# A change to a kernel

A Trainium2 kernel in Tile for eight cores. Each change is traced through the code before it is run; then its result is given, and at the end why.

## The inputs

From the reference program:

~~~python
kernel_name = 'mk_early_fusion_d1_tok_img768_r4_27a20b'
~~~

The reference program's inputs, by name, type and shape, before any split over the cores:

~~~text
x: bfloat16 [16, 3, 112, 112]
txt: bfloat16 [16, 128, 192]
L0_tok_W: bfloat16 [768, 192]
L0_tok_b: bfloat16 [192]
L0_tok_cls_token: bfloat16 [1, 1, 192]
L0_attn_w_qkv: bfloat16 [576, 192]
L0_attn_b_qkv: bfloat16 [576]
L0_attn_w_out: bfloat16 [192, 192]
L0_attn_b_out: bfloat16 [192]
L0_ffn_router_w: bfloat16 [8, 192]
L0_ffn_probe_w: bfloat16 [24, 192]
L0_ffn_router_emb: bfloat16 [8, 24]
L0_ffn_fatigue: bfloat16 [8]
L0_ffn_energy: bfloat16 [8]
L0_ffn_w_fast1: bfloat16 [8, 192, 768]
L0_ffn_w_slow1: bfloat16 [8, 192, 768]
L0_ffn_h_fast1: bfloat16 [8, 192, 768]
L0_ffn_m_gate1: bfloat16 [8]
L0_ffn_b1: bfloat16 [8, 768]
L0_ffn_w_fast2: bfloat16 [8, 768, 192]
L0_ffn_w_slow2: bfloat16 [8, 768, 192]
L0_ffn_h_fast2: bfloat16 [8, 768, 192]
L0_ffn_m_gate2: bfloat16 [8]
L0_ffn_b2: bfloat16 [8, 192]
~~~

## The kernel

This version passes the check below.

~~~python
import itertools
from concourse import bass, mybir
from concourse.libnrt import PhysicalAddress
from concourse.masks import make_identity
from concourse.replica_groups import get_dma_mask_from_physical, logical_to_physical_core_id
F32 = mybir.dt.float32
BF = mybir.dt.bfloat16
FH = mybir.dt.float16
U32 = mybir.dt.uint32
I32 = mybir.dt.int32
ET = mybir.EngineType
AF = mybir.ActivationFunctionType
ALU = mybir.AluOpType
AX = mybir.AxisListType
ALL = ("core_a", "core_b", "hbm")
GROUPS = [list(range(8))]
E_DIM = 192
NH = 12
def input_shard_spec():
    spec = {"x": (ALL, None, None, None), "txt": (ALL, None, None)}
    for n in ("w_fast1", "w_slow1", "h_fast1", "w_fast2", "w_slow2", "h_fast2"):
        spec["L0_ffn_" + n] = (ALL, None, None)
    spec["L0_ffn_m_gate1"] = (ALL,)
    spec["L0_ffn_m_gate2"] = (ALL,)
    spec["L0_ffn_b1"] = (ALL, None)
    return spec
def kernel(tc, ins, outs):
    nc = tc.nc
    out = outs[0]
    V, S, P, T, SY = nc.vector, nc.scalar, nc.gpsimd, nc.tensor, nc.sync
    g = lambda n: ins["L0_ffn_" + n]
    KP = lambda a: 96 + a
    seg = lambda ap: ap.rearrange("p (s c) -> p s c", c=206)[:, :, 0:178]
    with (
        tc.sbuf_pool(name="sb", bufs=1) as sb,
        tc.sbuf_pool(name="hp", bufs=1) as hp,
    ):
        def ld(eng, shape, src, name):
            t = sb.tile(shape, BF, name=name)
            eng.dma_start(out=t[:], in_=src)
            return t
        tile = lambda shape, dt, name: sb.tile(shape, dt, name=name)
        xs = tile([48, 157, 16], BF, "xs")
        h0t = tile([128, 2, E_DIM], BF, "h0t")
        wtok = tile([48, 16, E_DIM], BF, "wtok")
        wqkv = tile([72, 8, E_DIM], BF, "wqkv")
        wout = tile([96, 2, E_DIM + 1], BF, "wout")
        tokb = tile([1, E_DIM], BF, "tokb")
        clsv = tile([1, E_DIM], BF, "clsv")
        brow = tile([97, 576], BF, "brow")
        enf = tile([1, 16], BF, "enf")
        wf1, hf1, ws1 = [tile([97, 2, 768], BF, n) for n in ("wf1", "hf1", "ws1")]
        wf2, hf2, ws2 = [tile([128, 6, E_DIM], BF, n) for n in ("wf2", "hf2", "ws2")]
        rw = tile([8, E_DIM], BF, "rw")
        pw = tile([24, E_DIM], BF, "pw")
        emb = tile([8, 24], BF, "emb")
        b2 = tile([8, E_DIM], BF, "b2")
        mg = tile([128, 2], BF, "mg")
        mg32 = tile([128, 2], F32, "mg32")
        ident = tile([128, 128], FH, "ident")
        identb = tile([128, 128], BF, "identb")
        identp = tile([128, 128], FH, "identp")
        indp = tile([1, 128], BF, "indp")
        indc = tile([1, 128], BF, "indc")
        nhalf = tile([128, 3], F32, "nhalf")
        w1m = tile([128, 2, 768], BF, "w1m")
        w2m = tile([128, 6, E_DIM], BF, "w2m")
        w1all = tile([128, 8, 2, 768], BF, "w1all")
        w2all = tile([128, 8, 6, E_DIM], BF, "w2all")
        xT = tile([97, 2, 412], FH, "xT")
        h0T = tile([96, 2, 3, 128], FH, "h0T")
        oT = tile([97, 2, 3, 128], FH, "oT")
        qT = tile([128, 3, 412], FH, "qT")
        kT = tile([128, 3, 412], FH, "kT")
        qa = tile([128, 3, 384], FH, "qa")
        wqT = tile([97, 2, 2, NH, 32], FH, "wqT")
        wvT = tile([97, 2, E_DIM], FH, "wvT")
        woT = tile([97, 2, E_DIM], FH, "woT")
        msp = tile([128, 3, 3, 4, 32], FH, "msp")
        vT = tile([128, 2, NH, 17], FH, "vT")
        vP = tile([128, 2, NH, 17], FH, "vP")
        pT02 = tile([128, NH, 2, 178], FH, "pT02")
        pT1 = tile([128, NH, 206], FH, "pT1")
        pf02 = pT02[:].rearrange("p h i q -> p (h i q)")
        iot = tile([128, 3, 8], F32, "iot")
        iotf = tile([128, 768], FH, "iotf")
        ones = tile([128, 128], BF, "ones")
        tri = tile([128, 128], BF, "tri")
        x2b = tile([128, 3, 256], BF, "x2b")
        ysb2 = [tile([128, 2, 512], BF, f"yb{i}") for i in range(2)]
        ysort = tile([128, 2, 1080], BF, "ysort")
        evp = tile([64, 8, 2, E_DIM], BF, "evp")
        evt = tile([128, 8, 2, E_DIM], BF, "evt")
        wrN = tile([96, 2, 40], FH, "wrN")
        wz = tile([97, 2, 40], FH, "wz")
        bias = tile([128, 8], F32, "bias")
        h0q = tile([128, E_DIM], FH, "h0q")
        xw = xs[:, 1:157, :].rearrange("p (i t) x -> p i (t x)", i=2)[:, :, 0:784].rearrange("p i (h w) -> p i h w", h=7)
        def ld(eng, t, src):
            eng.dma_start(out=t, in_=src)
        def loads():
            V.memset(xs[:, 0:1, :], 0.0)
            V.memset(xs[:, 50:79, :], 0.0)
            for s in range(2):
                ld(P, h0t[64 * s : 64 * s + 64, :, :], ins["txt"].rearrange("i (p s) e -> s p i e", s=2)[s])
            ld(S, wtok[:], ins["L0_tok_W"].rearrange("(p x) e -> p x e", p=48))
            for c in range(3):
                for i in range(2):
                    ld((SY, P if c == 2 else S)[i], xw[16 * c : 16 * c + 16, i],
                       ins["x"][i, c, :, :].rearrange("(hp py) w -> py hp w", py=16))
            ld(SY, wqkv[:], ins["L0_attn_w_qkv"].rearrange("(p t) e -> p t e", t=8))
            ld(SY, brow[96:97, 0:576], ins["L0_attn_b_qkv"][:].unsqueeze(0))
            for t, n in ((wf1, "w_fast1"), (hf1, "h_fast1"), (ws1, "w_slow1")):
                ld(SY, t[0:96, :, :], g(n)[0, :, :].rearrange("(p a) f -> p a f", a=2))
            ld(SY, wf1[96:97, 1, :], g("b1")[:, :])
            for t, n in ((wf2, "w_fast2"), (hf2, "h_fast2"), (ws2, "w_slow2")):
                ld(SY, t[:], g(n)[0, :, :].rearrange("(p m) c -> p m c", m=6))
            ld(SY, wout[:, :, 0:E_DIM], ins["L0_attn_w_out"].rearrange("(p t) e -> p t e", t=2))
            ld(SY, wout[:, :, E_DIM : E_DIM + 1], ins["L0_attn_b_out"].rearrange("(p t) -> p t", t=2).unsqueeze(2))
            ld(SY, rw[:], g("router_w")[:, :])
            ld(SY, pw[:], g("probe_w")[:, :])
            ld(SY, emb[:], g("router_emb")[:, :])
            ld(SY, b2[:], g("b2")[:, :])
            ld(SY, enf[:, 0:8], g("energy")[:].unsqueeze(0))
            ld(SY, enf[:, 8:16], g("fatigue")[:].unsqueeze(0))
        def constants():
            make_identity(nc, ident[:])
            ld(P, tokb[:], ins["L0_tok_b"][:].unsqueeze(0))
            ld(P, clsv[:], ins["L0_tok_cls_token"][0, :, :])
            for i in range(2):
                ld(P, mg[:, i : i + 1], g(f"m_gate{i + 1}")[:].unsqueeze(0).to_broadcast([128, 1]))
            P.memset(nhalf[:], -0.5)
            P.memset(indp[:], 0.0)
            P.memset(indp[:, 1:50], 1.0)
            P.memset(indp[:, 79:128], 1.0)
            P.memset(indc[:], 0.0)
            P.memset(indc[:, 0:1], 1.0)
            P.memset(indc[:, 78:79], 1.0)
            P.memset(ones[:], 1.0)
            V.memset(msp[:], 0.0)
            V.tensor_copy(identb[:], ident[:])
            V.memset(wqT[:], 0.0)
            V.memset(wqT[96:97, 1, 1, :, 16:17], 1.0)
            V.memset(xT[96:97, :, :], 1.0)
            V.memset(kT[:, :, 178:206], 0.0)
            V.memset(qT[:, :, 178:206], 0.0)
        def constants2():
            P.memset(vT[:, :, :, 16:17], 1.0)
            P.memset(vP[:], 0.0)
            P.memset(vP[0:50, 0, :, 16:17], 1.0)
            P.memset(vP[64:128, 1, :, 16:17], 1.0)
            P.memset(pT1[:, :, 0:14], 1.0)
            P.memset(pT1[:, :, 192:206], 1.0)
            P.iota(iot[:], pattern=[[0, 3], [1, 8]], base=0, channel_multiplier=0, allow_small_or_imprecise_dtypes=True)
            P.iota(iotf[:], pattern=[[1, 768]], base=1, channel_multiplier=0, allow_small_or_imprecise_dtypes=True)
            P.memset(w1m[96:128, 0, :], 0.0)
            P.memset(w1m[96:128, 1, :], 0.0)
            P.memset(t1[96:97, 1, :], 0.0)
            P.affine_select(out=tri[:], in_=ones[:], compare_op=ALU.is_ge, fill=0.0, base=0, pattern=[[1, 128]], channel_multiplier=-1)
        t1 = ws1
        t2 = ws2
        fl = lambda t: t.rearrange("p m c -> p (m c)")
        def scale2():
            S.activation(fl(t2[:]), fl(ws2[:]), AF.Copy, scale=mg32[:, 1:2])
        def add1():
            V.tensor_tensor(out=fl(wf1[0:96]), in0=fl(wf1[0:96]), in1=fl(hf1[0:96]), op=ALU.add)
        def scale1():
            V.tensor_scalar(out=fl(t1[0:96]), in0=fl(ws1[0:96]), scalar1=mg32[0:96, 0:1], scalar2=None, op0=ALU.mult)
        def merge1(a):
            src = lambda t: t[0 : 96 + a, a, :].rearrange("p (k m) -> p m k", m=6)
            P.tensor_tensor(out=w1m[0 : 96 + a, a, :].rearrange("p (m k) -> p m k", m=6), in0=src(t1), in1=src(wf1), op=ALU.add)
        def add2():
            P.tensor_tensor(out=fl(wf2[:]), in0=fl(wf2[:]), in1=fl(hf2[:]), op=ALU.add)
        def spread():
            with tc.collective(replica_groups=GROUPS, shared_outs=[w1all[:], w2all[:]], sems=2) as cc:
                s1, s2 = cc.sems
                def cast(dst, src, sem):
                    return cc.remote_dma_broadcast_einops(
                        dst[:].rearrange("p r a f -> p r (a f)"), fl(src[:]), remote_sem=sem, repeat="R p f -> S p R f")
                i1 = cast(w1all, w1m, s1)
                late_memsets()
                P.tensor_tensor(out=fl(w2m[:]), in0=fl(wf2[:]), in1=fl(t2[:]), op=ALU.add)
                i2 = cast(w2all, w2m, s2)
                cc.wait_inc(s1, i1, acquire=[w1all[:]])
                cc.wait_inc(s2, i2, acquire=[w2all[:]])
        def late_memsets():
            P.tensor_copy(identp[:].rearrange("k (s p) -> k s p", s=2), ident[:].rearrange("k (p s) -> k s p", s=2))
            P.memset(x2b[:, :, 96:128], 0.0)
            P.memset(x2b[:, :, 224:256], 0.0)
            P.memset(x2b[:, :, 224:225], 1.0)
            for i in range(2):
                P.memset(ysb2[i][:, :, 0:356], 0.0)
            P.memset(ysort[:, :, 712:768], 0.0)
            P.memset(oT[96:97, :, :, :], 1.0)
        h0p = sb.tile([128, E_DIM], F32, name="h0p")
        h0 = [h0t[:, 0, :], h0p[:], h0t[:, 1, :]]
        def ln_stats(src, name):
            st = hp.tile([128, 6], F32, name=f"st{name}")
            V.bn_stats(out=st[:], in_=src)
            mv = hp.tile([128, 2], F32, name=f"mv{name}")
            V.bn_aggr(out=mv[:], in_=st[:])
            ve = hp.tile([128, 1], F32, name=f"ve{name}")
            V.tensor_scalar(out=ve[:], in0=mv[:, 1:2], scalar1=1e-5, scalar2=None, op0=ALU.add)
            rs = hp.tile([128, 1], F32, name=f"rs{name}")
            P.tensor_tensor(out=rs[:], in0=ve[:], in1=nhalf[:, 0:1], op=ALU.pow)
            return mv, rs
        def ln_norm(src, st, name):
            xn = hp.tile([128, E_DIM], FH, name=f"xn{name}")
            V.tensor_scalar(out=xn[:], in0=src, scalar1=st[0][:, 0:1], scalar2=st[1][:], op0=ALU.subtract, op1=ALU.mult)
            return xn
        with tc.psum_pool(name="psB", bufs=3) as psB:
            ring = itertools.cycle(range(3))
            sct = lambda dt=F32, shape=None: psB.tile(shape or [128, 4, 256], dt, name=f"sc{next(ring)}", bufs=1)
            ring2 = itertools.cycle(range(2))
            smt = lambda dt, shape: psB.tile(shape, dt, name=f"so{next(ring2)}", bufs=1)
            def untranspose(pt, xn):
                for a in range(2):
                    T.transpose(pt[:, a, :], xn[:, 96 * a : 96 * a + 96], ident[:])
            with tc.manual_schedule(engines={ET.PE, ET.DVE, ET.Activation, ET.Pool, ET.SP}):
                loads()
                constants()
                idle = smt(F32, [128, 512])
                for i in range(10):
                    T.matmul(idle[:], lhsT=msp[:, 0, 0, :, :].rearrange("p j d -> p (j d)"),
                             rhs=msp[:].rearrange("p t g j d -> p (t g j d)")[:, 0:512], start=True, stop=True)
                sa = [ln_stats(h0[t], f"a{t}") for t in (0, 2)]
                xn0 = ln_norm(h0[0], sa[0], "a0")
                xn2 = ln_norm(h0[2], sa[1], "a2")
                pe_ = smt(F32, [128, 512])
                pe = pe_[:, 0:E_DIM]
                for x in range(16):
                    T.matmul(pe, lhsT=xs[:, 0:128, x], rhs=wtok[:, x, :], start=(x == 0), stop=False)
                T.matmul(pe, lhsT=indp[:], rhs=tokb[:], start=False, stop=False)
                T.matmul(pe, lhsT=indc[:], rhs=clsv[:], start=False, stop=True)
                s1 = ln_stats(pe, "a1")
                S.copy(h0p[:], pe)
                constants2()
                pt0 = smt(FH, [96, 2, 128])
                untranspose(pt0, xn0)
                V.tensor_copy(xT[0:96, :, 0:128], pt0[:])
                pwq = sct(BF, [96, 2, 1024])
                for a in range(2):
                    for t in range(8):
                        T.transpose(pwq[:, a, 72 * t : 72 * t + 72], wqkv[:, t, 96 * a : 96 * a + 96], identb[0:72, 0:72])
                pt2 = sct(FH, [96, 2, 128])
                untranspose(pt2, xn2)
                wsrc = lambda a, k: pwq[:, a, 0:576].rearrange("e (t p) -> e t p", p=72)[:, :, 24 * k : 24 * k + 24]
                wsrch = lambda a, k: wsrc(a, k).rearrange("e t (h y) -> e h y t", y=2)
                wdst = lambda a, k: wqT[0:96, a, k, :, 0:16].rearrange("e h (y t) -> e h y t", y=2)
                for a in range(2):
                    S.mul(wdst(a, 0), wsrch(a, 0), 0.25)
                S.mul(wqT[96:97, 1, 0, :, 0:16], brow[96:97, 0:192].rearrange("p (h d) -> p h d", h=NH), 0.25)
                S.copy(xT[0:96, :, 256:384], pt2[:])
                for a in range(2):
                    V.tensor_copy(wdst(a, 1), wsrch(a, 1))
                V.tensor_copy(wqT[96:97, 1, 1, :, 0:16], brow[96:97, 192:384].rearrange("p (h d) -> p h d", h=NH))
                xn1 = ln_norm(h0p[:], s1, "a1")
                pt1 = smt(FH, [96, 2, 128])
                untranspose(pt1, xn1)
                S.copy(xT[0:96, :, 128:256], pt1[:])
                pval = sct()[:, 0, 0:1]
                T.matmul(pval, lhsT=indp[:], rhs=ones[0:1, 0:1], start=True, stop=False)
                T.matmul(pval, lhsT=indc[:], rhs=ones[0:1, 0:1], start=False, stop=True)
                def raw_transpose(t):
                    src, i_, dt = (h0q[:], ident, FH) if t == 1 else (h0[t], identb, BF)
                    pt = smt(dt, [96, 2, 128])
                    for c in range(2):
                        T.transpose(pt[:, c, :], src[:, c::2], i_[:])
                    S.copy(h0T[:, :, t, :], pt[:])
                V.tensor_copy(mg32[:], mg[:])
                padv = hp.tile([128, 1], F32, name="padv")
                V.tensor_scalar(out=padv[:], in0=pval, scalar1=99.0, scalar2=-99.0, op0=ALU.mult, op1=ALU.add)
                V.tensor_scalar(out=iot[:, 1, :], in0=iot[:, 1, :], scalar1=padv[:], scalar2=None, op0=ALU.add)
                def project(gq):
                    for qk in (1, 0):
                        pp = smt(F32, [128, 512])
                        for a in range(2):
                            T.matmul(pp[:, 0:356], lhsT=wqT[0 : KP(a), a, qk, 4 * gq : 4 * gq + 4, :], rhs=seg(xT[0 : KP(a), a, :]), start=(a == 0), stop=(a == 1))
                        (V.tensor_copy if gq == 2 or gq + qk == 0 else S.copy)(seg((qT, kT)[qk][:, gq, :]), pp[:, 0:356].rearrange("p (s c) -> p s c", s=2))
                def values():
                    pv = sct()
                    for t in range(3):
                        for a in range(2):
                            T.matmul(pv[:, t, 0:192], lhsT=xT[0 : KP(a), a, 128 * t : 128 * t + 128], rhs=wvT[0 : KP(a), a, :], start=(a == 0), stop=(a == 1))
                    pvv = pv[:, :, 0:192].rearrange("p t (h d) -> p t h d", h=NH)
                    S.copy(vT[:, :, :, 0:16], pvv[:, 0:3:2])
                    S.copy(vP[0:50, 0, :, 0:16], pvv[0:50, 1])
                    S.copy(vP[64:128, 1, :, 0:16], pvv[64:128, 1])
                    V.memset(vP[64:78, 1, :, :], 0.0)
                def scores(ps, kind, gq, jp, lhs, rhs, w):
                    for i in range(2):
                        for jj in range(2):
                            j = 2 * jp + jj
                            if kind == "T":
                                c0, m, off, slot = 256 * i, 128, 0, i
                            else:
                                c0, m, off, slot = 128 + 64 * i, 64, 64 * i, 0
                            T.matmul(ps[off : off + m, 2 * jj + slot, 0:178],
                                     lhsT=lhs[32 * j : 32 * j + 32, gq, c0 : c0 + m],
                                     rhs=rhs[32 * j : 32 * j + 32, gq, 206 * i : 206 * i + 178],
                                     start=True, stop=True, tile_position=(32 * j, off))
                def maxes(gq, kind, jp):
                    ps = sct()
                    scores(ps, kind, gq, jp, qT, kT, 0)
                    js = slice(2 * jp, 2 * jp + 2)
                    pv = ps[:].rearrange("p (j t) c -> p j t c", j=2)
                    if kind == "T":
                        V.tensor_reduce(out=msp[:, 0::2, gq, js, 16].rearrange("p t j -> p j t"), in_=pv[:, :, :, 0:178], axis=AX.X, op=ALU.max, negate=True)
                    else:
                        V.tensor_reduce(out=msp[:, 1, gq, js, 16], in_=pv[:, :, 0, 0:178], axis=AX.X, op=ALU.max, negate=True)
                def fold(gq):
                    pm = smt(F32, [128, 512]) if gq < 2 else sct(F32, [128, 1024])
                    T.matmul(pm[:, 0:384], lhsT=ident[:], rhs=qT[:, gq, 0:384], start=True, stop=False)
                    for t in range(3):
                        T.matmul(pm[:, 128 * t : 128 * t + 128], lhsT=msp[:, t, gq, :, :].rearrange("p j d -> p (j d)"), rhs=ident[:], start=False, stop=(t == 2))
                    S.copy(qa[:, gq, :], pm[:, 0:384])
                def exps(gq, kind, jp):
                    ps = sct()
                    scores(ps, kind, gq, jp, kT, qa, 1)
                    pv = ps[:].rearrange("p (j t) c -> p j t c", j=2)
                    h = 4 * gq + 2 * jp
                    if kind == "T":
                        S.activation(pT02[:, h : h + 2, :, :], pv[:, :, :, 0:178], AF.Exp)
                    else:
                        S.activation(pT1[:, h : h + 2, 14:192], pv[:, :, 0, 0:178], AF.Exp)
                def av(gq, ts):
                    for t in ts:
                        for h in range(4 * gq, 4 * gq + 4):
                            hs = slice(17 * h, 17 * h + 17)
                            for i in (t // 2,) if t != 1 else (0, 1):
                                if t != 1:
                                    o_, w, q = po02[:, i, hs], 128, 50 * i
                                else:
                                    o_, w, q = po1[64 * i : 64 * i + 64, hs], 64, (-14 if i else 128)
                                c0 = (2 * h + i) * 178 + q
                                T.matmul(o_, lhsT=pf02[:, c0 : c0 + w], rhs=vT[:, i, h, :], start=True, stop=False)
                                T.matmul(o_, lhsT=pT1[:, h, 14 + q : 14 + q + w], rhs=vP[:, i, h, :], start=False, stop=True)
                sq = hp.tile([8, 24], F32, name="sq")
                nsq = hp.tile([8, 2], F32, name="nsq")
                rn = hp.tile([8, 1], F32, name="rn")
                ef = hp.tile([1, 8], F32, name="ef")
                efh = hp.tile([1, 8], FH, name="efh")
                def router_norm():
                    V.tensor_tensor(out=sq[:], in0=emb[:], in1=emb[:], op=ALU.mult)
                    V.tensor_reduce(out=nsq[:, 0:1], in_=sq[:], axis=AX.X, op=ALU.add)
                    V.tensor_scalar(out=nsq[:, 1:2], in0=nsq[:, 0:1], scalar1=1e-24, scalar2=None, op0=ALU.max)
                    P.tensor_tensor(out=rn[:], in0=nsq[:, 1:2], in1=nhalf[0:8, 0:1], op=ALU.pow)
                gn = hp.tile([8, 1], F32, name="gn")
                rwb = hp.tile([8, E_DIM], F32, name="rwb")
                rwc = hp.tile([8, E_DIM], FH, name="rwc")
                pwc = hp.tile([24, E_DIM], FH, name="pwc")
                embu = hp.tile([8, 24], FH, name="embu")
                ebT = hp.tile([24, 8], FH, name="ebT")
                cm = hp.tile([24, 2], F32, name="cm")
                def router_rows():
                    V.tensor_tensor(out=gn[:], in0=nsq[:, 0:1], in1=rn[:], op=ALU.mult)
                    V.tensor_reduce(out=cm[:, 0:1], in_=pw[:], axis=AX.X, op=ALU.add)
                    V.tensor_scalar(out=gn[:], in0=gn[:], scalar1=0.02 / E_DIM, scalar2=0.02 / E_DIM, op0=ALU.mult, op1=ALU.add)
                    V.tensor_scalar(out=cm[:, 0:1], in0=cm[:, 0:1], scalar1=-1.0 / E_DIM, scalar2=None, op0=ALU.mult)
                    V.tensor_scalar(out=rwb[:], in0=rw[:], scalar1=gn[:], scalar2=None, op0=ALU.add)
                    V.tensor_scalar(out=pwc[:], in0=pw[:], scalar1=cm[:, 0:1], scalar2=None, op0=ALU.add)
                    V.tensor_reduce(out=cm[0:8, 1:2], in_=rwb[:], axis=AX.X, op=ALU.add)
                    V.tensor_scalar(out=embu[:], in0=emb[:], scalar1=rn[:], scalar2=0.02, op0=ALU.mult, op1=ALU.mult)
                    V.tensor_scalar(out=cm[0:8, 1:2], in0=cm[0:8, 1:2], scalar1=-1.0 / E_DIM, scalar2=None, op0=ALU.mult)
                    V.tensor_tensor(out=ef[:], in0=enf[:, 0:8], in1=enf[:, 8:16], op=ALU.subtract)
                    V.tensor_scalar(out=rwc[:], in0=rwb[:], scalar1=cm[0:8, 1:2], scalar2=None, op0=ALU.add)
                    V.tensor_scalar(out=efh[:], in0=ef[:], scalar1=0.1, scalar2=None, op0=ALU.mult)
                def out_weights():
                    pw_ = smt(BF, [97, 2, 192])
                    for t in range(2):
                        for a in range(2):
                            T.transpose(pw_[0 : KP(a), t, 96 * a : 96 * a + 96], wout[:, t, 96 * a : 96 * a + KP(a)], identb[0:96, 0:96])
                    for a in range(2):
                        S.copy(woT[0 : KP(a), a, :].rearrange("e (f t) -> e t f", t=2), pw_[0 : KP(a), :, 96 * a : 96 * a + 96])
                def router_cols():
                    T.matmul(po1[0:24, 256:264], lhsT=embu[:], rhs=ident[0:8, 0:8], start=True, stop=True)
                    for t in range(2):
                        T.matmul(po1[0:96, 272 + 40 * t : 280 + 40 * t], lhsT=rwc[:, t::2], rhs=ident[0:8, 0:8], start=True, stop=True)
                        T.matmul(po1[0:96, 288 + 40 * t : 312 + 40 * t], lhsT=pwc[:, t::2], rhs=ident[0:24, 0:24], start=True, stop=True)
                    V.tensor_copy(ebT[:], po1[0:24, 256:264])
                    src = po1[0:96, 272:352].rearrange("p (t f) -> p t f", t=2)
                    V.tensor_copy(wrN[:, :, 0:8], src[:, :, 0:8])
                    V.tensor_copy(wrN[:, :, 16:40], src[:, :, 16:40])
                def router_out():
                    for t in range(2):
                        T.matmul(po1[0:96, 352 + 8 * t : 360 + 8 * t], lhsT=pwc[:, t::2], rhs=ebT[:], start=True, stop=True)
                    T.matmul(po1[:, 368:376], lhsT=ones[0:1, :], rhs=efh[:], start=True, stop=True)
                    V.tensor_copy(wrN[:, :, 8:16], po1[0:96, 352:368].rearrange("p (t f) -> p t f", t=2))
                    V.tensor_copy(bias[:], po1[:, 368:376])
                def router_through():
                    for a in range(2):
                        o_ = po1[0 : KP(a), 416 + 48 * a : 456 + 48 * a]
                        for t in range(2):
                            T.matmul(o_, lhsT=wout[:, t, 96 * a : 96 * a + KP(a)], rhs=wrN[:, t, :], start=(t == 0), stop=(t == 1))
                    for a in range(2):
                        V.tensor_copy(wz[0 : KP(a), a, :], po1[0 : KP(a), 416 + 48 * a : 456 + 48 * a])
                units = [("T", 0), ("T", 1), ("P", 0), ("P", 1)]
                project(0)
                for a in range(2):
                    S.copy(wvT[0:96, a, :].rearrange("e (p t) -> e p t", t=8), wsrc(a, 2).rearrange("e t p -> e p t"))
                S.copy(wvT[96:97, 1, :], brow[96:97, 384:576])
                def M(gq, n):
                    maxes(gq, *units[n])
                def E(gq, n):
                    exps(gq, *units[n])
                M(0, 0)
                M(0, 1)
                project(1)
                scale2()
                S.copy(h0q[:], h0p[:])
                add2()
                M(0, 2)
                raw_transpose(0)
                M(0, 3)
                raw_transpose(2)
                add1()
                M(1, 0)
                scale1()
                merge1(0)
                merge1(1)
                router_norm()
                spread()
                values()
                fold(0)
                project(2)
                M(1, 1)
                E(0, 0)
                raw_transpose(1)
                M(1, 2)
                E(0, 1)
                M(1, 3)
                E(0, 2)
                E(0, 3)
                M(2, 0)
                fold(1)
                M(2, 1)
                E(1, 0)
                out_weights()
                M(2, 2)
                E(1, 1)
                M(2, 3)
                E(1, 2)
                E(1, 3)
                fold(2)
                router_rows()
                po1 = psB.tile([128, 512], F32, name="so0", bufs=1)
                po02 = psB.tile([128, 2, 256], F32, name="so1", bufs=1)
                av(0, (0, 2))
                E(2, 0)
                E(2, 1)
                av(0, (1,))
                router_cols()
                E(2, 2)
                av(1, (0, 2))
                router_out()
                E(2, 3)
                av(1, (1,))
                router_through()
                po = [po02[:, 0, 0:204], po1[:, 0:204], po02[:, 1, 0:204]]
                po = [p.rearrange("p (h d) -> p h d", h=NH) for p in po]
                z = [po1[:, 256 + 64 * t : 296 + 64 * t] for t in range(3)]
                acc = tile([128, 3, E_DIM], F32, "acc")
                acc16 = tile([128, E_DIM], FH, "acc16")
                ons = [hp.tile([128, NH, 16], FH, name=f"on{t}") for t in range(3)]
                mv2 = [hp.tile([128, 2], F32, name=f"mvb{t}") for t in range(3)]
                lg = hp.tile([128, 3, 8], F32, name="lg")
                mx = hp.tile([128, 3, 8], F32, name="mx")
                mi = hp.tile([128, 3, 8], U32, name="mi")
                pq = hp.tile([128, 3, 24], F32, name="pq")
                ns = hp.tile([128, 3], F32, name="ns")
                vg = hp.tile([128, 3, 2], F32, name="vg")
                rr = hp.tile([128, 3, 2], F32, name="rr")
                def s_attend(t):
                    av(2, (t,))
                rcs = [hp.tile([128, NH, 1], F32, name=f"rc{t}") for t in range(3)]
                def s_rec(t):
                    V.reciprocal(out=rcs[t][:], in_=po[t][:, :, 16:17])
                def s_norm(t):
                    V.tensor_tensor(out=ons[t][:], in0=po[t][:, :, 0:16], in1=rcs[t][:].to_broadcast([128, NH, 16]), op=ALU.mult)
                def s_turn(t):
                    pt = sct(FH, [96, 2, 128])
                    untranspose(pt, ons[t][:].rearrange("p h d -> p (h d)"))
                    S.copy(oT[0:96, :, t, :], pt[:])
                def s_proj(t):
                    pj = sct(F32, [128, 1024])[:, 0:E_DIM]
                    for a in range(2):
                        T.matmul(pj, lhsT=oT[0 : KP(a), a, t, :], rhs=woT[0 : KP(a), a, :], start=(a == 0), stop=(a == 1))
                    for c in range(2):
                        T.matmul(z[t], lhsT=h0T[:, c, t, :], rhs=wrN[:, c, :], start=(c == 0), stop=False)
                    for a in range(2):
                        T.matmul(z[t], lhsT=oT[0 : KP(a), a, t, :], rhs=wz[0 : KP(a), a, :], start=False, stop=(a == 1))
                    V.tensor_tensor(out=acc[:, t, :], in0=pj, in1=h0[t], op=ALU.add)
                    S.activation(pq[:, t, :], z[t][:, 16:40], AF.Square, accum_out=ns[:, t : t + 1])
                def s_stat(t):
                    st = hp.tile([128, 6], F32, name=f"stb{t}")
                    V.bn_stats(out=st[:], in_=acc[:, t, :])
                    return st
                sts = {}
                def s_stat1(t):
                    sts[t] = s_stat(t)
                def s_stat2(t):
                    V.bn_aggr(out=mv2[t][:], in_=sts[t][:])
                def s_guard1(t):
                    V.tensor_scalar(out=vg[:, t, 0:1], in0=mv2[t][:, 1:2], scalar1=1e-5, scalar2=None, op0=ALU.add)
                def s_guard2(t):
                    V.scalar_tensor_tensor(out=vg[:, t, 1:2], in0=vg[:, t, 0:1], scalar=1e-24, in1=ns[:, t : t + 1], op0=ALU.mult, op1=ALU.max)
                def s_log1(t):
                    V.scalar_tensor_tensor(out=lg[:, t, :], in0=z[t][:, 0:8], scalar=rr[:, t, 0:1], in1=bias[:], op0=ALU.mult, op1=ALU.add)
                def s_log2(t):
                    V.scalar_tensor_tensor(out=lg[:, t, :], in0=z[t][:, 8:16], scalar=rr[:, t, 1:2], in1=lg[:, t, :], op0=ALU.mult, op1=ALU.add)
                def s_max(t):
                    V.max(out=mx[:, t, :], in_=lg[:, t, :])
                def s_idx(t):
                    V.max_index(out=mi[:, t, :], in_max=mx[:, t, :], in_values=lg[:, t, :])
                def normed(t):
                    V.tensor_scalar(out=x2b[:, t, :].rearrange("p (a c) -> p a c", a=2)[:, :, 0:96], in0=acc[:, t, :].rearrange("p (c a) -> p a c", a=2),
                                    scalar1=mv2[t][:, 0:1], scalar2=rr[:, t, 0:1], op0=ALU.subtract, op1=ALU.mult)
                order = (0, 2, 1)
                for t in order:
                    s_attend(t)
                s_rec(0)
                s_rec(2)
                s_norm(0)
                s_norm(2)
                s_rec(1)
                s_norm(1)
                def s_pow(ts):
                    n = len(range(3)[ts])
                    P.tensor_tensor(out=rr[:, ts, :], in0=vg[:, ts, :], in1=nhalf[:, 0:n].unsqueeze(2).to_broadcast([128, n, 2]), op=ALU.pow)
                for t in order:
                    s_turn(t)
                s_proj(0)
                s_proj(2)
                for step in (s_stat1, s_stat2, s_guard1, s_guard2):
                    step(0)
                    step(2)
                s_pow(slice(0, 3, 2))
                s_proj(1)
                for step in (s_stat1, s_stat2, s_guard1, s_guard2):
                    step(1)
                s_pow(slice(1, 2))
                for step in (s_log1, s_log2, s_max, s_idx):
                    step(0)
                    step(2)
                s_log1(1)
                normed(0)
                s_log2(1)
                normed(2)
                s_max(1)
                s_idx(1)
                P.tensor_copy(acc16[:], acc[:, 1, :])
                P.memset(evp[0:1, 0, 0, 0:2], 0.0)
                P.memset(evt[0:1, 0, 0, 0:2], 0.0)
                mm = hp.tile([128, 3, 2, 2, 8], BF, name="mm")
                iob = iot[:].unsqueeze(2).to_broadcast([128, 3, 2, 8])
                mib = mi[:, :, 0:2].unsqueeze(3).to_broadcast([128, 3, 2, 8])
                V.tensor_tensor(out=mm[:, :, :, 0, :], in0=iob, in1=mib, op=ALU.is_equal)
                V.tensor_tensor(out=mm[:, :, :, 1, :], in0=iob, in1=mib, op=ALU.is_gt)
                normed(1)
                pcnt = po02[:].rearrange("p a f -> p (a f)")
                ptot = pcnt[:, 0:16].rearrange("p (k e) -> p k e", k=2)
                prk = pcnt[:, 256:280].rearrange("p (k e) -> p k e", k=3)
                for t in range(3):
                    for j in range(2):
                        T.matmul(ptot, lhsT=ones[:], rhs=mm[:, t, j, :, :], start=(t + j == 0), stop=(t + j == 3))
                for t in range(3):
                    seq = [(tri, t, j) for j in range(2)] + [(ones, u, j) for u in range(t) for j in range(2)]
                    for n, (w, u, j) in enumerate(seq):
                        T.matmul(prk[:, t, :], lhsT=w[:], rhs=mm[:, u, j, 0, :], start=(n == 0), stop=(n == len(seq) - 1))
                cnt = hp.tile([1, 16], I32, name="cnt")
                msum = hp.tile([128, 3, 8], F32, name="msum")
                V.tensor_tensor(out=msum[:], in0=mm[:, :, 0, 0, :], in1=mm[:, :, 1, 0, :], op=ALU.add)
                V.tensor_scalar(out=cnt[:, 0:8], in0=ptot[0:1, 0, :], scalar1=1.0, scalar2=None, op0=ALU.max)
                V.tensor_copy(cnt[:, 8:16], ptot[0:1, 1, :])
                rk = sb.tile([128, 3, 8], F32, name="rk")
                V.tensor_tensor(out=rk[:], in0=prk, in1=msum[:], op=ALU.mult)
                offs = sb.tile([128, 1, 8], F32, name="offs")
                V.tensor_copy(offs[:], ptot[:, 1:2, :])
        why = "counts are clamped to 1..356 and offsets to 0..712 by construction"
        NMAX = 356
        gs = [sb.tile([128, 3, NMAX], BF, name=f"gs{i}") for i in range(3)]
        xg = [sb.tile([128, 2, 512], BF, name=f"xg{i}") for i in range(3)]
        hr = [sb.tile([128, 2, 512], BF, name=f"hr{i}") for i in range(3)]
        hx = [sb.tile([128, 6, 512], BF, name=f"hx{i}") for i in range(2)]
        gp = sb.tile([128, 3, 2, 768], FH, name="gp")
        gpa = sb.tile([128, 3, 768], FH, name="gpa")
        gpT = sb.tile([128, 6, 384], FH, name="gpT")
        with tc.psum_pool(name="psD", bufs=4) as psD:
            sh = lambda ap, eng, e: ap.shape_from_register(eng.shape_register(e))
            def onehot(e):
                for t in range(3):
                    V.tensor_scalar(out=gs[e % 3][:, t, :], in0=iotf[:, 0:NMAX], scalar1=rk[:, t, e : e + 1], scalar2=None, op0=ALU.is_equal)
            def warm(ps, n):
                for i in range(n):
                    T.matmul(ps, lhsT=ident[:], rhs=iotf[:, 0:512], start=True, stop=True)
            def gather(e):
                px = psD.tile([128, 2, 512], F32, name="pp")
                warm(px[:, 0, :], 1 if e else 0)
                for a in range(2):
                    for t in range(3):
                        T.matmul(sh(px[:, a, 0:NMAX], T, e), lhsT=x2b[:, t, 128 * a : 128 * a + 128], rhs=sh(gs[e % 3][:, t, :], T, e), start=(t == 0), stop=(t == 2))
                S.activation(sh(xg[e % 3][:, :, 0:NMAX], S, e), sh(px[:, :, 0:NMAX], S, e), AF.Copy)
            def fc1(e, mps):
                for mp in mps:
                    ph = psD.tile([128, 2, 512], F32, name="pp")
                    for mi_ in range(2):
                        m = 2 * mp + mi_
                        for a in range(2):
                            T.matmul(sh(ph[:, mi_, 0:NMAX], T, e), lhsT=w1all[:, e, a, 128 * m : 128 * m + 128], rhs=sh(xg[e % 3][:, a, 0:NMAX], T, e), start=(a == 0), stop=(a == 1))
                    r = hr[mp]
                    if e < 5 and mp > 0:
                        S.activation(sh(r[:, :, 0:NMAX], S, e), sh(ph[:, :, 0:NMAX], S, e), AF.Relu)
                    else:
                        V.tensor_scalar(out=sh(r[:, :, 0:NMAX], V, e), in0=sh(ph[:, :, 0:NMAX], V, e), scalar1=0.0, scalar2=None, op0=ALU.max)
                    S.activation(sh(hx[e % 2][:, 2 * mp : 2 * mp + 2, 0:NMAX], S, e), sh(r[:, :, 0:NMAX], S, e), AF.Square)
            def fc2(e):
                py = psD.tile([128, 2, 512], F32, name="pp")
                for a in range(2):
                    for m in range(6):
                        T.matmul(sh(py[:, a, 0:NMAX], T, e), lhsT=w2all[:, e, m, 64 * a : 64 * a + 128], rhs=sh(hx[e % 2][:, m, 0:NMAX], T, e), start=(m == 0), stop=(m == 5))
                if e < 4:
                    S.activation(sh(ysb2[e % 2][:, :, 0:NMAX], S, e), sh(py[:, :, 0:NMAX], S, e), AF.Copy)
                else:
                    V.tensor_scalar(out=sh(ysb2[e % 2][:, :, 0:NMAX], V, e), in0=sh(py[:, :, 0:NMAX], V, e), scalar1=1.0, scalar2=None, op0=ALU.mult)
                (V if e == 7 else P).tensor_copy(ysort[:, :, bass.ds(orr[e], NMAX)], ysb2[e % 2][:, :, 0:NMAX])
            turn = [ident[:], identp[:], ident[:]]
            def scat(k):
                pt = psD.tile([128, 2, 512], F32, name="pp")
                for t in range(3):
                    T.matmul(pt[:, 0, 128 * t : 128 * t + 128], lhsT=gpa[:, t, 128 * k : 128 * k + 128], rhs=turn[t], start=True, stop=True)
                S.copy(gpT[:, k, :], pt[:, 0, 0:384])
            def load_counts(et, eng, dims):
                _, nr = nc.values_load_multi_w_load_instructions(cnt[0:1, 0:8], engines=[et], min_val=1, max_val=NMAX, skip_runtime_bounds_check_because=why)
                for e in range(0, 8, 4):
                    eng.move_shape([eng.shape_register(e + i) for i in range(4)], [[(1, nr[e + i])] + dims for i in range(4)])
            sink = sb.tile([128, 1], F32, name="sink")
            slot = sb.tile([128, 3, 2], F32, name="slot")
            g12 = sb.tile([128, 3, 2, 1], F32, name="g12")
            gT = sb.tile([8, 3, 128], BF, name="gT")
            def slots():
                rko = hp.tile([128, 3, 1, 8], F32, name="rko")
                V.tensor_tensor(out=rko[:, :, 0, :], in0=rk[:], in1=offs[:].to_broadcast([128, 3, 8]), op=ALU.add)
                rks = hp.tile([128, 3, 2, 8], F32, name="rks")
                V.tensor_tensor(out=rks[:], in0=mm[:, :, :, 0, :], in1=rko[:].to_broadcast([128, 3, 2, 8]), op=ALU.mult)
                d = hp.tile([128, 3, 1], F32, name="d")
                V.tensor_tensor(out=d[:], in0=mx[:, :, 1:2], in1=mx[:, :, 0:1], op=ALU.subtract)
                V.tensor_reduce(out=slot[:], in_=rks[:], axis=AX.X, op=ALU.add)
                ex = hp.tile([128, 3, 1], F32, name="ex")
                S.activation(ex[:], d[:], AF.Exp)
                return ex
            def gating(ex):
                d = hp.tile([128, 3, 1], F32, name="d1")
                V.tensor_scalar(out=d[:], in0=ex[:], scalar1=1.0, scalar2=None, op0=ALU.add)
                V.reciprocal(out=g12[:, :, 0, :], in_=d[:])
                V.tensor_tensor(out=g12[:, :, 1, :], in0=g12[:, :, 0, :], in1=ex[:], op=ALU.mult)
            def bias_gates():
                gm = hp.tile([128, 3, 2, 8], F32, name="gm")
                V.tensor_tensor(out=gm[:], in0=mm[:, :, :, 0, :], in1=g12[:].to_broadcast([128, 3, 2, 8]), op=ALU.mult)
                gb = hp.tile([128, 3, 8], BF, name="gb")
                V.tensor_tensor(out=gb[:], in0=gm[:, :, 0, :], in1=gm[:, :, 1, :], op=ALU.add)
                return gb
            def bias_transpose(gb):
                pg = psD.tile([8, 3, 128], F32, name="pp")
                for t in range(3):
                    T.matmul(pg[:, t, :], lhsT=gb[:, t, :], rhs=turn[t], start=True, stop=True)
                S.copy(gT[:], pg[:])
            def weights(t):
                for j in range(2):
                    V.tensor_scalar(out=gp[:, t, j, :], in0=iotf[:], scalar1=slot[:, t, j : j + 1], scalar2=g12[:, t, j, :], op0=ALU.is_equal, op1=ALU.mult)
                P.tensor_tensor(out=gpa[:, t, :], in0=gp[:, t, 0, :], in1=gp[:, t, 1, :], op=ALU.add)
            with tc.manual_schedule(engines={ET.PE, ET.DVE, ET.Activation}):
                load_counts(ET.PE, T, [])
                load_counts(ET.Activation, S, [(512, 2)])
                onehot(0)
                gather(0)
                onehot(1)
                load_counts(ET.DVE, V, [(512, 2)])
                _, orr = nc.values_load_multi_w_load_instructions(cnt[0:1, 8:16], engines=[ET.Pool, ET.DVE], min_val=0, max_val=712, skip_runtime_bounds_check_because=why)
                gather(1)
                onehot(2)
                for e in range(8):
                    fc1(e, (0, 1, 2))
                    if e < 6:
                        gather(e + 2)
                    if e > 0:
                        fc2(e - 1)
                    if e < 5:
                        onehot(e + 3)
                    if e == 0:
                        ex = slots()
                    if e == 1:
                        gating(ex)
                    if 1 < e < 5:
                        weights(e - 2)
                    if e == 4:
                        gb = bias_gates()
                    if e == 5:
                        bias_transpose(gb)
                    if e > 4:
                        scat(2 * (e - 5))
                        scat(2 * (e - 5) + 1)
                fc2(7)
                pa = [psD.tile([128, 2, 512], F32, name="pp") for i in range(2)]
                po = [pa[0][:, 0, 0:192], pa[0][:, 1, 0:192], pa[1][:, 0, 0:192]]
                warm(pa[1][:, 1, :], 2)
                for t in (1, 2, 0):
                    T.matmul(po[t], lhsT=gT[:, t, :], rhs=b2[:], start=True, stop=False)
                T.matmul(po[1], lhsT=identp[:], rhs=acc16[:], start=False, stop=False)
                V.tensor_copy(sink[:], pa[1][:, 1, 0:1])
            yk = sb.tile([128, 6, E_DIM], BF, name="yk")
            with tc.manual_schedule(engines={ET.PE, ET.DVE, ET.Activation}):
                def untr(k2):
                    for j in range(2):
                        ks = slice(128 * (2 * k2 + j), 128 * (2 * k2 + j) + 128)
                        T.matmul(pts[k2][:, 192 * j : 192 * j + 128], lhsT=ysort[:, 0, ks], rhs=identb[:], start=True, stop=True)
                        T.matmul(pts[k2][:, 192 * j + 128 : 192 * j + 192], lhsT=ysort[:, 1, ks], rhs=identb[:, 64:128], start=True, stop=True)
                    (V.tensor_copy if k2 == 1 else S.copy)(yk[:, 2 * k2 : 2 * k2 + 2, :], pts[k2][:, 0:384])
                pts = [psD.tile([128, 2, 512], F32, name="pp")[:, 0, :] for i in range(2)] + [pa[1][:, 1, :]]
                for k2 in range(3):
                    untr(k2)
                ysb = [sb.tile([128, E_DIM], BF, name=f"ysb{t}") for t in range(3)]
                for t in (1, 2, 0):
                    for k in range(6):
                        T.matmul(po[t], lhsT=gpT[:, k, 128 * t : 128 * t + 128], rhs=yk[:, k, :], start=False, stop=(k == 5))
                    if t == 1:
                        V.tensor_copy(ysb[t][:], po[t])
                    else:
                        V.tensor_tensor(out=ysb[t][:], in0=po[t], in1=acc[:, t, :], op=ALU.add)
        with tc.collective(replica_groups=GROUPS, shared_outs=[evp[:], evt[:]], sems=3) as cc:
            of = out.rearrange("(r i) n c -> i r (n c)", i=2)
            for arm in tc.SwitchCoreId([ET.Pool, ET.SP, ET.Activation], n=128):
                rank = arm.logical % 8
                phys = [logical_to_physical_core_id(arm.logical - rank + r) for r in range(8)]
                dst = PhysicalAddress.from_phys(phys[0])
                to = dict(pid=dst.pnc, routing_id=dst.rid, dma_engine_mask=get_dma_mask_from_physical(phys[rank], phys[0]))
                for s in range(2):
                    cc.remote_dma(evp[:, rank, s, :], ysb[1][64 * s : 64 * s + 64, :], remote_sem=cc.sems[0], **to)
                for i in (1, 0):
                    for s in range(2):
                        cc.remote_dma(evt[64 * i : 64 * i + 64, rank, s, :], ysb[2 * i][64 * s : 64 * s + 64, :], remote_sem=cc.sems[1 + i], **to)
                if rank == 0:
                    total = sum(get_dma_mask_from_physical(phys[r], phys[0]).bit_count() for r in range(8))
                    cc.wait_inc(cc.sems[0], 2 * total, acquire=[evp[:]])
                    for i, eng in ((0, SY), (1, S)):
                        eng.dma_start(out=of[i, :, 0 : 50 * E_DIM].rearrange("r (p f) -> p r f", f=2 * E_DIM), in_=evp[39 * i : 39 * i + 25, :, :, :].rearrange("p r s c -> p r (s c)"))
                    for i, eng in ((1, SY), (0, S)):
                        cc.wait_inc(cc.sems[1 + i], 2 * total, acquire=[evt[64 * i : 64 * i + 64]])
                        eng.dma_start(out=of[i, :, 50 * E_DIM : 178 * E_DIM].rearrange("r (p f) -> p r f", f=2 * E_DIM),
                                      in_=evt[64 * i : 64 * i + 64, :, :, :].rearrange("p r s c -> p r (s c)"))
~~~

## The check

Each version is built for the chip and then run in the instruction-level simulator with its race detector on. The run must end, and the outputs must be finite and agree with the reference within bounds. A version can fail by a data race, a semaphore race, a deadlock, NaN or inf, wrong values, a read of memory that it has not written, or a refusal by the build. The simulator fills memory that was never written with NaN and refuses most reads of bytes that still belong to an earlier tile. Tile gives a tile its slot at its first write; tiles of one tag take their slots in the order in which the code first writes them, while other ready work may be reordered; a deadlock over slots is found when the kernel is built.

## Change 1, to the kernel above

~~~diff
--- before.py
+++ after.py
@@ -613,16 +613,24 @@
                     else:
                         V.tensor_scalar(out=sh(r[:, :, 0:NMAX], V, e), in0=sh(ph[:, :, 0:NMAX], V, e), scalar1=0.0, scalar2=None, op0=ALU.max)
                     S.activation(sh(hx[e % 2][:, 2 * mp : 2 * mp + 2, 0:NMAX], S, e), sh(r[:, :, 0:NMAX], S, e), AF.Square)
-            def fc2(e):
+            def fc2(e, orr):
                 py = psD.tile([128, 2, 512], F32, name="pp")
-                for a in range(2):
-                    for m in range(6):
-                        T.matmul(sh(py[:, a, 0:NMAX], T, e), lhsT=w2all[:, e, m, 64 * a : 64 * a + 128], rhs=sh(hx[e % 2][:, m, 0:NMAX], T, e), start=(m == 0), stop=(m == 5))
+                order = [(a, m) for a in range(2) for m in range(6)] if e < 7 else [(a, m) for m in range(6) for a in range(2)]
+                if e == 7:
+                    for a in range(2):
+                        warm(py[:, a, :], 1)
+                for a, m in order:
+                    T.matmul(sh(py[:, a, 0:NMAX], T, e), lhsT=w2all[:, e, m, 64 * a : 64 * a + 128], rhs=sh(hx[e % 2][:, m, 0:NMAX], T, e), start=(m == 0), stop=(m == 5))
+                if e == 7:
+                    V.tensor_copy(ysort[:, 0, bass.ds(orr[7], NMAX)], py[:, 0, 0:NMAX])
+                    S.copy(ysort[:, 1, bass.ds(orr[7], NMAX)], py[:, 1, 0:NMAX])
+                    V.memset(ysort[:, :, 712:768], 0.0)
+                    return
                 if e < 4:
                     S.activation(sh(ysb2[e % 2][:, :, 0:NMAX], S, e), sh(py[:, :, 0:NMAX], S, e), AF.Copy)
                 else:
                     V.tensor_scalar(out=sh(ysb2[e % 2][:, :, 0:NMAX], V, e), in0=sh(py[:, :, 0:NMAX], V, e), scalar1=1.0, scalar2=None, op0=ALU.mult)
-                (V if e == 7 else P).tensor_copy(ysort[:, :, bass.ds(orr[e], NMAX)], ysb2[e % 2][:, :, 0:NMAX])
+                P.tensor_copy(ysort[:, :, bass.ds(orr[e], NMAX)], ysb2[e % 2][:, :, 0:NMAX])
             turn = [ident[:], identp[:], ident[:]]
             def scat(k):
                 pt = psD.tile([128, 2, 512], F32, name="pp")
@@ -675,7 +683,7 @@
                 gather(0)
                 onehot(1)
                 load_counts(ET.DVE, V, [(512, 2)])
-                _, orr = nc.values_load_multi_w_load_instructions(cnt[0:1, 8:16], engines=[ET.Pool, ET.DVE], min_val=0, max_val=712, skip_runtime_bounds_check_because=why)
+                _, orr = nc.values_load_multi_w_load_instructions(cnt[0:1, 8:15], engines=[ET.Pool], min_val=0, max_val=712, skip_runtime_bounds_check_because=why)
                 gather(1)
                 onehot(2)
                 for e in range(8):
@@ -683,7 +691,7 @@
                     if e < 6:
                         gather(e + 2)
                     if e > 0:
-                        fc2(e - 1)
+                        fc2(e - 1, orr)
                     if e < 5:
                         onehot(e + 3)
                     if e == 0:
@@ -695,11 +703,13 @@
                     if e == 4:
                         gb = bias_gates()
                     if e == 5:
+                        _, last = nc.values_load_multi_w_load_instructions(cnt[0:1, 15:16], engines=[ET.Activation, ET.DVE], min_val=0, max_val=712, skip_runtime_bounds_check_because=why)
+                        orr = (*orr, *last)
                         bias_transpose(gb)
                     if e > 4:
                         scat(2 * (e - 5))
                         scat(2 * (e - 5) + 1)
-                fc2(7)
+                fc2(7, orr)
                 pa = [psD.tile([128, 2, 512], F32, name="pp") for i in range(2)]
                 po = [pa[0][:, 0, 0:192], pa[0][:, 1, 0:192], pa[1][:, 0, 0:192]]
                 warm(pa[1][:, 1, :], 2)
@@ -712,10 +722,14 @@
                 def untr(k2):
                     for j in range(2):
                         ks = slice(128 * (2 * k2 + j), 128 * (2 * k2 + j) + 128)
-                        T.matmul(pts[k2][:, 192 * j : 192 * j + 128], lhsT=ysort[:, 0, ks], rhs=identb[:], start=True, stop=True)
-                        T.matmul(pts[k2][:, 192 * j + 128 : 192 * j + 192], lhsT=ysort[:, 1, ks], rhs=identb[:, 64:128], start=True, stop=True)
+                        for a in range(2):
+                            o_ = pts[k2][:, 192 * j + 64 * a : 192 * j + 64 * a + 128]
+                            if k2 < 2:
+                                T.transpose(o_, ysort[:, a, ks], identb[:])
+                            else:
+                                T.matmul(o_, lhsT=ysort[:, a, ks], rhs=identb[:], start=True, stop=True)
                     (V.tensor_copy if k2 == 1 else S.copy)(yk[:, 2 * k2 : 2 * k2 + 2, :], pts[k2][:, 0:384])
-                pts = [psD.tile([128, 2, 512], F32, name="pp")[:, 0, :] for i in range(2)] + [pa[1][:, 1, :]]
+                pts = [psD.tile([128, 2, 1024], BF, name="pp")[:, 0, :] for i in range(2)] + [pa[1][:, 1, :]]
                 for k2 in range(3):
                     untr(k2)
                 ysb = [sb.tile([128, E_DIM], BF, name=f"ysb{t}") for t in range(3)]
~~~

### Trace

1. The hunks in order.
 - `fc2(e, orr)`: the e == 7 matmul order becomes (m, a), and two `warm` matmuls go into py. py is copied straight to `ysort` by DVE (row 0) and Activation (row 1), then a DVE memset covers columns 712:768. `ysb2` is skipped for e == 7.
 - The offsets load shrinks to `cnt[0:1, 8:15]`, on Pool only.
 - The call sites pass `orr`.
 - At e == 5, one value `cnt[0:1, 15:16]` is loaded on Activation and DVE and appended to `orr`.
 - `untr`: both halves are written 128 columns wide at 64-column offset. k2 = 0, 1 use `T.transpose` into bf16 tiles of tag "pp"; k2 = 2 uses matmuls into `pa[1][:, 1, :]`.

2. Indices of `orr`. The first load yields seven values, for cnt 8..14. Calls at loop e = 1..5 use fc2(0..4), so `orr[0..4]`. At e = 5 the append comes after fc2(4) and gives a tuple of eight. Loops 6 and 7 use `orr[5]` and `orr[6]`, and the final call uses `orr[7]`, which is cnt[15]. Pool copies e = 0..6 use only Pool-loaded values. DVE and Activation use only `orr[7]`, loaded for exactly those engines. cnt was written by `V.tensor_copy(cnt[:, 8:16], ptot[0:1, 1, :])` in the earlier block. Every engine has the register it uses.

3. Accumulation in py for e = 7. The order is (0,0), (1,0), (0,1), (1,1) and so on to (0,5), (1,5). Two groups are open at once. Does one clear the other's bits? py is [128, 2, 512] F32, so each `a` row is 2048 bytes, one bank. The Trainium skill's PSUM page confines the clear of a first matmul to the bank holding its output. The groups are in different banks, and start falls at m == 0 for each, so neither is damaged.

4. Columns past the count. The matmuls write only count7 columns under `sh(...)`, while `py[:, 0, 0:NMAX]` reads 356. Are the others unwritten? `warm(py[:, a, :], 1)` writes 512 columns of each bank first with `ident` and `iotf`, giving values 1..512. The following start=True clears bits of the whole bank but not data, so those columns stay readable and finite. The warm and the group are both on PE in program order. NaN does not arise here.

5. Where those finite wrong columns land. `ptot[:, 1, :]` counts selections with a smaller expert index. There are 356 valid tokens with two selections each, 712 in total; padding is shifted by -99 and counts nowhere. So off7 + count7 = 712 and count7 <= 356.
 - Example count7 = 90: off7 = 622, columns 622..711 are good, 712..977 hold warm values.
 - Example count7 = 0: off7 = 712, the clamped single column lands at 712, and the rest run to 1067.
 - Example count7 = 356: off7 = 356, columns 356..711, nothing left over.
 
 The largest end is 712 + 356 = 1068, inside 1080. `V.memset(ysort[:, :, 712:768], 0.0)` clears all of the excess that `untr` reads, since it reads columns 0..767. Valid slots are 1..712 against `iotf` base 1, so columns 0..711, and the memset hits none of them.

6. Order of the writers of `ysort`. Pool copy e = 6 may spill garbage into expert 7's range and must precede the direct copies. Both direct copies overlap its bytes, so Tile's tracked write-after-write makes them wait. The memset on DVE follows the DVE copy and overlaps the Activation copy of row 1, so it also waits for Activation. PE's reads in `untr` overlap all of these. DVE reads py bank 0 and Activation reads py bank 1; different banks, hence no collision. Row 0 spans at most elements 0..1067, row 1 begins at 1080, so the two parallel copies are disjoint. No unordered pair is left.

7. Operand rules for the copies. F32 PSUM input to bf16 SBUF output with a register offset in 2-byte elements is element-aligned. Activation and DVE both may read PSUM. Each is a plain [128, 356] pair of shapes.

8. Slots of "pp". The bf16 tile is 2 × 1024 × 2 = 4096 bytes, the same as 2 × 512 × 4, so four slots still fill eight banks. First writes at the tail run scat(4), scat(5), py7, pa[1], pa[0], pts0, pts1. pts0 needs scat(5)'s slot, freed by `S.copy(gpT...)`; pts1 needs py7's slot, freed after the two copies. Those copies wait on PE's earlier matmuls and Pool's e = 6 copy, neither of which waits on pts. In DVE order, memset then waits on the Activation copy, and `sink` waits on the `pa[1]` warm, which PE can reach. py7's warm now comes before hx is needed, and its slot comes from an older finished tile. No cycle closes.

9. Overlapping outputs in `untr`. For j = 0, a = 0 writes columns 0..127 and a = 1 writes 64..191; for j = 1 they are 192..319 and 256..383. Columns 64..127 are written twice. Does the second add, or hold other features? fc2 takes `w2all[..., 64 * a : 64 * a + 128]`, so ysort row 0 holds features 0..127 and row 1 holds 64..191. The row-1 transpose at offset 64 therefore puts feature f at column f, the same value. The PSUM page says a 2-byte transpose never accumulates; the k2 = 2 matmuls have start=True and overwrite. PE writes land in issue order. Total 384 columns, matching `pts[k2][:, 0:384]`.

10. Transpose legality. Input bf16, identity bf16 [128, 128], output bf16. The PSUM page's pairing rule needs unit step, even length and a 4-byte start: starts 0, 64, 192, 256 elements are even and the length is 128. Each output lies in `[:, 0, :]`, 2048 bytes, one bank. For k2 = 2, `pa[1][:, 1, :]` is another bank than `po[2]`, whose open group keeps its bits; the `sink` read of that bank precedes the overwrite through tracking.

11. Precision. For e = 7 the F32 sum is rounded once to bf16, as `ysb2` did; transposing bf16 moves bits. The final sum uses the same yk values.

12. Weighing. The riskiest new access is the 356-column read of py with its spill past 712. It is closed by the two `warm` matmuls and by `V.memset(ysort[:, :, 712:768], 0.0)`. What remains is the builder's treatment of a one-value load and an Activation output at a register offset; the printed lines show no fault in either. The forecast is a pass.

Verdict before the run: it passes the check (chance of passing: 84 in 100).

### Result

The version passed the check.

## Why change 1 passed

A near version read memory that it had not written, or went out of bounds:

~~~text
concourse.bass_interp.WorkerFailure: Worker process crashed during simulation: 1 (exit code 1), 2 (exit code 1), 3 (exit code 1), 4 (exit code 1), 5 (exit code 1), 6 (exit code 1), 7 (exit code 1), 8 (exit code 1)
Worker 1 raised RuntimeError: Attempt to read data for sbuf tensor hx1_858 (id: 130) accessed memory that's partially uninitialized
(The other workers' errors are in this exception's `raised`, and on stderr.)
~~~

From that version to this one:

~~~diff
--- before.py
+++ after.py
@@ -617,9 +617,9 @@
                 py = psD.tile([128, 2, 512], F32, name="pp")
                 order = [(a, m) for a in range(2) for m in range(6)] if e < 7 else [(a, m) for m in range(6) for a in range(2)]
+                if e == 7:
+                    for a in range(2):
+                        warm(py[:, a, :], 1)
                 for a, m in order:
-                    if e == 7 and m == 0:
-                        T.matmul(py[:, a, 0:NMAX], lhsT=w2all[:, e, m, 64 * a : 64 * a + 128], rhs=hx[e % 2][:, m, 0:NMAX], start=True, stop=False)
-                    else:
-                        T.matmul(sh(py[:, a, 0:NMAX], T, e), lhsT=w2all[:, e, m, 64 * a : 64 * a + 128], rhs=sh(hx[e % 2][:, m, 0:NMAX], T, e), start=(m == 0), stop=(m == 5))
+                    T.matmul(sh(py[:, a, 0:NMAX], T, e), lhsT=w2all[:, e, m, 64 * a : 64 * a + 128], rhs=sh(hx[e % 2][:, m, 0:NMAX], T, e), start=(m == 0), stop=(m == 5))
                 if e == 7:
                     V.tensor_copy(ysort[:, 0, bass.ds(orr[7], NMAX)], py[:, 0, 0:NMAX])
~~~

The riskiest access is the full-width read of `py` for expert 7: `S.copy(ysort[:, 1, bass.ds(orr[7], NMAX)], py[:, 1, 0:NMAX])` and its DVE twin read 356 columns, while the accumulating matmuls write only as many as expert 7's count. `warm(py[:, a, :], 1)` writes all 512 columns of each bank first, from `ident` and `iotf`, which are complete. The PSUM page says a starting matmul clears bits over the bank, not data, so the tail stays finite. It lands from column 712 on, because offset plus count is 712, and `V.memset(ysort[:, :, 712:768], 0.0)` removes all of it that `untr` reads.

The near version filled the tail with `rhs=hx[e % 2][:, m, 0:NMAX]` at m == 0. For e = 7 that is `hx[1]`, written only by experts 1, 3, 5 and 7, each over its count of columns. Columns past the largest of those counts were never written. The message names `hx1_858` as partially uninitialized; the instruction is not named, but it can only be this matmul, the sole full-width read of `hx`; every other one is cut by `sh(...)` to a count already written. The deciding rule, no read of unwritten SBUF, comes from the check and the message. Here every read of `hx` is cut by `sh(...)`.

The trace in hindsight. The forecast was right. Step 4 decided it: the warm matmuls make columns past the count finite before the 356-wide read. Step 5 completes it: 622 + 356 = 978, so the last column is 977, and the largest end is 712 + 356 = 1068, inside 1080. The pass settles step 12's two open doubts for the build and the simulator: the one-value load and the Activation output at a register offset. Steps 6, 8 and 10 lean on Tile's dependency tracking; the pass bears that out in this run and settles nothing about the chip.

To carry over. When a copy with a fixed width replaces one cut to a runtime count, check who writes the columns past the count in the PSUM source, and that whatever fills them reads only fully written operands; then check where the spilled columns land and what clears them.
